# A change to a kernel

A Trainium2 kernel in raw Bass. Each change is traced through the code before it is run; then its result is given, and at the end why.

## The inputs

From the reference program:

~~~python
kernel_name = 'mk_gnn_resnorm_d1_gnn_r8_069b1b'
_drawn_inputs = setup_inputs
def setup_inputs(seed: int=0):
    np.random.seed(seed)
    _w = jnp.asarray
    def _rec_inputs():
        import jax
        import jax.numpy as jnp
        _gk = jax.random.key(seed)
        x = -0.000202 + 1 * jax.random.normal(jax.random.fold_in(_gk, 1), (12500, 64), jnp.float32)
        src = jax.random.randint(jax.random.fold_in(_gk, 2), (400000,), 0, 12500, jnp.int32)
        dst = jnp.minimum((12500 * jax.random.uniform(jax.random.fold_in(_gk, 3), (400000,)) ** 2.0).astype(jnp.int32), 99999)
        _o = jnp.argsort(dst, stable=True)
        src = src[_o]
        dst = dst[_o]
        edge_attr_41 = -0.000138925 + 0.999911 * jax.random.normal(jax.random.fold_in(_gk, 12), (400000, 41), jnp.float32)
        return (x, src, dst, edge_attr_41)
    x, src, dst, edge_attr_41 = _rec_inputs()
    def _L0_gnn_setup():
        import jax, jax.numpy as jnp
        import numpy as np
        N_NODES = 12500
        N_EDGES = 150000
        NODE_F = 64
        EDGE_F = 41
        EPS = 1e-05
        def _bn(x, gamma, beta):
            m = x.mean(axis=0)
            v = x.var(axis=0)
            return gamma * (x - m) * jax.lax.rsqrt(v + EPS) + beta
        key = jax.random.key(seed)
        ks = jax.random.split(key, 12)
        cat = 2 * NODE_F + EDGE_F
        return {'node_feats': jax.random.normal(ks[0], (N_NODES, NODE_F), dtype=jnp.float32), 'edge_feats': jax.random.normal(ks[1], (N_EDGES, EDGE_F), dtype=jnp.float32), 'src': jax.random.randint(ks[2], (N_EDGES,), 0, N_NODES, dtype=jnp.int32), 'dst': jax.random.randint(ks[3], (N_EDGES,), 0, N_NODES, dtype=jnp.int32), 'W1': jax.random.normal(ks[4], (NODE_F, cat), dtype=jnp.float32) / np.sqrt(cat), 'b1': jnp.zeros((NODE_F,), dtype=jnp.float32), 'W2': jax.random.normal(ks[5], (NODE_F, cat), dtype=jnp.float32) / np.sqrt(cat), 'b2': jnp.zeros((NODE_F,), dtype=jnp.float32), 'g1': jnp.ones((NODE_F,), dtype=jnp.float32), 'bt1': jnp.zeros((NODE_F,), dtype=jnp.float32), 'g2': jnp.ones((NODE_F,), dtype=jnp.float32), 'bt2': jnp.zeros((NODE_F,), dtype=jnp.float32), 'g3': jnp.ones((NODE_F,), dtype=jnp.float32), 'bt3': jnp.zeros((NODE_F,), dtype=jnp.float32)}
    _L0_gnn_all = _L0_gnn_setup()
    _L0_gnn_in = {k: v for k, v in _L0_gnn_all.items() if k in ('W1', 'b1', 'W2', 'b2', 'g1', 'bt1', 'g2', 'bt2', 'g3', 'bt3')}
    del _L0_gnn_all
    return {'x': x, 'src': src, 'dst': dst, 'edge_attr_41': edge_attr_41, 'L0_gnn_W1': _L0_gnn_in['W1'], 'L0_gnn_b1': _L0_gnn_in['b1'], 'L0_gnn_W2': _L0_gnn_in['W2'], 'L0_gnn_b2': _L0_gnn_in['b2'], 'L0_gnn_g1': _L0_gnn_in['g1'], 'L0_gnn_bt1': _L0_gnn_in['bt1'], 'L0_gnn_g2': _L0_gnn_in['g2'], 'L0_gnn_bt2': _L0_gnn_in['bt2'], 'L0_gnn_g3': _L0_gnn_in['g3'], 'L0_gnn_bt3': _L0_gnn_in['bt3']}
def setup_inputs(seed=0):
    import zlib
    import numpy as np
    out = dict(_drawn_inputs(seed))
    spreads = {'L0_gnn_b1': (0.0, 0.8),
     'L0_gnn_b2': (0.0, 0.1),
     'L0_gnn_g1': (1.0, 0.6),
     'L0_gnn_bt1': (0.0, 0.8),
     'L0_gnn_g2': (1.0, 0.6),
     'L0_gnn_bt2': (0.0, 0.8),
     'L0_gnn_g3': (1.0, 0.2),
     'L0_gnn_bt3': (0.0, 0.1)}
    factors = {}
    for name, (base, spread) in spreads.items():
        noise = np.random.default_rng([zlib.crc32(name.encode()), seed]).standard_normal(out[name].shape)
        drawn = base * np.exp(spread * noise) if base else spread * noise
        out[name] = jnp.asarray(drawn.astype(out[name].dtype))
    for name, factor in factors.items():
        out[name] = (out[name] * factor).astype(out[name].dtype)
    return out
~~~

## The kernel

This version passes the check below. Parts that the changes do not touch are left out, as marked.

~~~python
import concourse.bass as bass
from concourse import mybir
from contextlib import ExitStack
NODES, EDGES, D, EF = 12500, 400000, 64, 41
P = 128
TS = 8
SUP = TS * P
SR = 4
COLS = SUP // 2
RC = SR * COLS
TILES = EDGES // P
ROUNDS = -(-EDGES // (SR * SUP))
SUPERS = ROUNDS * SR
ALL_TILES = SUPERS * TS
PAD_EDGES = SUPERS * SUP
LAST = TILES // TS
LAST_TILES = TILES - LAST * TS
NB = -(-NODES // P)
PAD_NODES = NB * P
GT = 4
GROUPS = ALL_TILES // GT
WIN = 64
AGG_COLS = PAD_NODES + 2 * WIN
XT_COLS = -(-NB // 16) * 8 * P
KF = 112
EPS = 1e-5
# ... lines 27 to 29 left out
ALU = mybir.AluOpType
ACT = mybir.ActivationFunctionType
AX = mybir.AxisListType
Y_MAX = 40.0
EXP_MAX = 1e18
FB = 7
HB = 9
HG = 3
EB = 3
PARTS = 3
def real_tiles(s):
    return max(0, min(TS, TILES - s * TS))
def gnn_kernel(nc, xT, xn, src_cols, dst_cols, dst_rows, edgeT, w_edge, w_dst, params, wcol,
               ident_in, fold_in, nodecol_in, iota_in, out):
    ctx = ExitStack()
    with ctx:
        def sb(name, shape, dt=f32, c=ctx):
            return c.enter_context(nc.sbuf_tensor(name, shape, dt))
        def pb(name, shape, c, dt=f32):
            return c.enter_context(nc.psum_tensor(name, shape, dt))
        def sem(name, c=ctx):
            return c.enter_context(nc.semaphore(name))
        z_dram = nc.dram_tensor("z_dram", [ROUNDS, P, RC], f32).ap()
        gmin_dram = nc.dram_tensor("gmin_dram", [ROUNDS, GROUPS // ROUNDS], i32).ap()
        gmax_dram = nc.dram_tensor("gmax_dram", [ROUNDS, GROUPS // ROUNDS], i32).ap()
        blk_dram = nc.dram_tensor("blk_dram", [ROUNDS, SR, 2], i32).ap()
        span_dram = nc.dram_tensor("span_dram", [ROUNDS, 1], i32).ap()
        ident = sb("ident", [P, P])
        fold = sb("fold", [P, P])
        par = sb("par", [P, 6])
        wc = sb("wc", [P, 1])
        gmin_row = sb("gmin_row", [1, GROUPS], i32)
        gmax_row = sb("gmax_row", [1, GROUPS], i32)
        span_row = sb("span_row", [1, ROUNDS], i32)
        span_top = sb("span_top", [1, 1], i32)
        dst_rel = sb("dst_rel", [P, ALL_TILES])
        coef1 = sb("coef1", [P, 2])
        coef2 = sb("coef2", [P, 2])
        stats = sb("stats", [P, LAST + 1, 6])
        iota = sb("iota", [P, WIN])
        high_y = sb("high_y", [1, 1], i32)
        c1 = ExitStack()
        with c1:
# ... lines 73 to 94 left out
            G = sb("G", [P, SR, TS, D], f32, c1)
# ... lines 96 to 111 left out
            KB = COLS // D
# ... lines 113 to 123 left out
            @b1.gpsimd
            def _(pool):
                def body(r, first, last):
                    for q in range(SR):
                        if not first:
                            pool.wait_ge(g_turned, r * SR + q - SR + 1)
                        pool.wait_ge(src_in[q], (r + 1) * 16)
                        pool.sem_inc(passed, 1)
                        for t in range(TS):
                            nc.gpsimd.indirect_dma_start(
                                out=G[:, q, t, :], out_offset=None, in_=xn,
                                in_offset=bass.IndirectOffsetOnAxis(ap=src_ix[:, q, t:t + 1], axis=0),
                            ).then_inc(gathered[q], 16)
                rounds(pool, body)
            @b1.sync
            def _(sp):
                def load_src(r, q, first):
                    if not first:
                        sp.wait_ge(gathered[q], r * (16 * TS))
                    sp.dma_start(src_ix[:, q, :], src_cols[bass.ds(r * SR + q, 1), :, :].rearrange(
                        "o p t -> (o p) t")).then_inc(src_in[q], 16)
                for q in range(SR):
                    load_src(0, q, True)
                sp.dma_start(dst_r[:], dst_rows).then_inc(s_dr, 16)
                sp.dma_start(w_d[:], w_dst).then_inc(s_x, 16)
                sp.dma_start(xT_s[:], xT).then_inc(s_x, 16)
                for t, s in ((ident, ident_in), (w_e, w_edge), (nodecol, nodecol_in), (fold, fold_in),
                             (par, params), (wc, wcol), (iota, iota_in)):
                    sp.dma_start(t[:], s).then_inc(s_c, 16)
                sp.dma_start(dst_c[:], dst_cols).then_inc(s_dc, 16)
                sp.wait_ge(rng, 6)
                sp.dma_start(blk_dram, bs[:]).then_inc(s_tab, 16)
                sp.dma_start(gmin_dram, gm[:, 0, :]).then_inc(s_tab, 16)
                sp.dma_start(gmax_dram, gm[:, 1, :]).then_inc(s_tab, 16)
                sp.dma_start(span_dram, span[:]).then_inc(s_tab, 16)
                sp.wait_ge(s_tab, 64)
                for t, s, e in ((blk_row, blk_dram, "r s t -> (r s t)"), (gmin_row, gmin_dram, "r g -> (r g)"),
                                (gmax_row, gmax_dram, "r g -> (r g)"), (span_row, span_dram, "r o -> (r o)")):
                    sp.dma_start(t[:], s.rearrange(e)[None, :]).then_inc(s_row, 16)
                sp.dma_start(gmin_b[:], gmin_dram.rearrange("r g -> (r g)").partition_broadcast(P)
                             ).then_inc(s_gb, 16)
                def body(r, first, last):
                    for q in range(SR):
                        s = r * SR + q
                        if not first:
                            load_src(r, q, False)
                            sp.wait_ge(z_done, s - SR + 1)
                        sp.dma_start(xe[D:KF, q, :], edgeT[bass.ds(s, 1), :, :].rearrange("o k e -> (o k) e")
                                     ).then_inc(edge_in[q], 16)
                        if not first:
                            sp.wait_ge(counted, s - SR + 1)
                            sp.sem_inc(passed, 1)
                        sp.dma_start(dst_b[:, q, :],
                                     dst_rows[bass.ds(r, 1), q * SUP:(q + 1) * SUP].rearrange(
                                         "o e -> (o e)").partition_broadcast(P)).then_inc(dst_in[q], 16)
                rounds(sp, body)
            @b1.vector
            def _(dve):
# ... lines 182 to 239 left out
                def body(r, first, last):
                    for q in range(SR):
# ... lines 242 to 247 left out
                        if not last or s < LAST:
                            nc.vector.bn_stats(stats[:, bass.ds(s, 1), :], zt[:, q, :]).then_inc(counted, 1)
                        elif s == LAST:
                            low, high = min(GT, LAST_TILES) * P, max(0, LAST_TILES - GT) * P
                            nc.vector.bn_stats(stats[0:D, s, :], zt[0:D, q, 0:low])
                            nc.vector.bn_stats(stats[D:P, s, :], zt[D:P, q, 0:high]).then_inc(counted, 1)
                marks(0, 0)
                dve.wait_ge(s_gb, 16)
                dve.wait_ge(s_dc, 16)
                nc.vector.tensor_tensor(dst_rel[:].rearrange("p (g t) -> p g t", t=GT),
                                        dst_c[:].rearrange("p (g t) -> p g t", t=GT),
                                        gmin_b[:].rearrange("p (g o) -> p g o", o=1).to_broadcast(
                                            [P, GROUPS, GT]), ALU.subtract).then_inc(rel_done, 1)
                rounds(dve, body)
            @b1.tensor
            def _(pe):
                pe.wait_ge(s_x, 32)
                for i, (b0, n) in enumerate(banks):
                    if i >= SR:
                        pe.wait_ge(less_one, i - SR + 1)
                    for k in range(n):
                        o, col = i % 2, i // 2 * KB + k
                        m = nc.tensor.matmul(ps_z[i % SR][:, k * D:(k + 1) * D],
                                             xT_s[o * D:(o + 1) * D, col * P:(col + 1) * P],
                                             w_d[o * D:(o + 1) * D, :], start=True, stop=True)
                    m.then_inc(pd_mm, 1)
                pe.wait_ge(less_one, len(banks))
                pe.wait_ge(zeroed, 1)
                pe.wait_ge(s_row, 64)
                pe.wait_ge(s_c, 112)
                pe.sem_inc(one_used, 1)
                seen = pe.alloc_register("marks_seen")
                pe.reg_mov(seen, 0)
                def from_dst(r, q, early):
                    s = r * SR + q
                    z = ps_z[q]
                    lo, hi = super_blocks(pe, s)
                    if not early:
                        pe.wait_ge(zt_ready, s - SR + 1)
                    for o in range(2):
                        nc.tensor.matmul(z[o * D:(o + 1) * D, :], zero[:, 0:D], zero[:], start=True, stop=False)
                    with pe.Fori(lo, hi + 1):
                        pe.reg_add(seen, seen, 1)
                        pe.wait_ge(one_ready, pe.snap(seen, min_val=1))
                        for part in range(PARTS):
                            for o in range(2):
                                m = nc.tensor.matmul(z[o * D:(o + 1) * D, :], pd_cur[:, q % 2, part, :],
                                                     one_t[:, q % 2, o * COLS:(o + 1) * COLS],
                                                     start=False, stop=False)
                        m.then_inc(one_used, 1)
                def body(r, first, last):
                    for q in range(SR):
                        s = r * SR + q
                        if not first or q >= 2:
                            pe.wait_ge(xe_ready, s - 1)
                        pe.wait_ge(gathered[q], (r + 1) * (16 * TS))
                        pe.sem_inc(passed, 1)
                        for t in range(TS):
                            m = nc.tensor.transpose(ps_x[q % 2][:, t * P:(t + 1) * P], G[:, q, t, :], ident[:])
                        m.then_inc(g_turned, 1)
                        if q + 1 < SR:
                            from_dst(r, q + 1, first)
                        elif not last:
                            from_dst(r + 1, 0, False)
                        pe.wait_ge(xe_ready, s + 1)
                        pe.wait_ge(edge_in[q], (r + 1) * 16)
                        for o in range(2):
                            m = nc.tensor.matmul(ps_z[q][o * D:(o + 1) * D, :], w_e[:],
                                                 xe[:, q, o * COLS:(o + 1) * COLS], start=False, stop=True)
                        m.then_inc(z_done, 1)
                from_dst(0, 0, True)
                rounds(pe, body)
            @b1.scalar
            def _(act):
                for i in range(len(banks) + 2):
                    if i < len(banks):
                        b0, n = banks[i]
                        act.wait_ge(pd_mm, i + 1)
                        nc.scalar.copy(pd[:, b0:b0 + n, 0, :],
                                       ps_z[i % SR][:, 0:n * D].rearrange("p (b d) -> p b d", d=D)
                                       ).then_inc(first_part, 1)
                    if 1 <= i <= len(banks):
                        j = i - 1
                        b0, n = banks[j]
                        act.wait_ge(less_one, j + 1)
                        nc.scalar.copy(pd[:, b0:b0 + n, 1, :],
                                       rest1[:, j % 2, 0:n * D].rearrange("p (b d) -> p b d", d=D)
                                       ).then_inc(second_part, 1)
                    if i >= 2:
                        j = i - 2
                        b0, n = banks[j]
                        act.wait_ge(less_two, j + 1)
                        nc.scalar.copy(pd[:, b0:b0 + n, 2, :],
                                       rest2[:, j % 2, 0:n * D].rearrange("p (b d) -> p b d", d=D)
                                       ).then_inc(third_part, 1)
                def body(r, first, last):
                    for q in range(SR):
                        s = r * SR + q
                        act.wait_ge(g_turned, s + 1)
                        if not first:
                            act.wait_ge(z_done, s - SR + 1)
                        nc.scalar.copy(xe[0:D, q, :], ps_x[q % 2][:]).then_inc(xe_ready, 1)
                        act.wait_ge(z_done, s + 1)
                        if not first:
                            act.wait_ge(z_out[q], r * 16)
                            act.wait_ge(counted, s - SR + 1)
                        nc.scalar.copy(zt[:, q, :], ps_z[q][:]).then_inc(zt_ready, 1)
                        act.wait_ge(zt_ready, s + 1)
                        act.dma_start(z_dram[bass.ds(r, 1), :, q * COLS:(q + 1) * COLS].rearrange(
                            "o p c -> (o p) c"), zt[:, q, :]).then_inc(z_out[q], 16)
                rounds(act, body)
                for q in range(SR):
                    act.wait_ge(z_out[q], ROUNDS * 16)
        def coefficients(name, coef, gamma, beta, bound=None):
            c = ExitStack()
            with c:
                v = sb(name + "_v", [P, 14], f32, c)
                top = sb(name + "_top", [1, 1], f32, c)
                ps = pb(name + "_ps", [P, 2], c)
                ps_b = pb(name + "_ps_b", [1, P], c)
                done, summed, rooted = sem(name + "_done", c), sem(name + "_summed", c), sem(name + "_rooted", c)
                blk = c.enter_context(nc.Block())
                @blk.vector
                def _(dve):
                    n = [0]
                    def then(i):
                        n[0] += 1
                        i.then_inc(done, 1)
                        dve.wait_ge(done, n[0])
                    nc.vector.memset(v[:, 2:14], 0.0)
                    then(nc.vector.bn_aggr(v[:, 0:2], stats[:].rearrange("p s k -> p (s k)")))
                    then(nc.vector.tensor_tensor(v[:, 2:3], v[:, 0:1], wc[:], ALU.mult))
                    dve.wait_ge(summed, 1)
                    then(nc.vector.tensor_copy(v[:, 3:4], ps[:, 0:1]))
                    then(nc.vector.tensor_tensor(v[:, 4:5], v[:, 0:1], v[:, 3:4], ALU.subtract))
                    then(nc.vector.tensor_tensor(v[:, 5:6], v[:, 4:5], v[:, 4:5], ALU.mult))
                    then(nc.vector.tensor_tensor(v[:, 6:7], v[:, 5:6], v[:, 1:2], ALU.add))
                    then(nc.vector.tensor_tensor(v[:, 7:8], v[:, 6:7], wc[:], ALU.mult))
                    dve.wait_ge(summed, 2)
                    then(nc.vector.tensor_scalar(v[:, 8:9], ps[:, 1:2], EPS, None, ALU.add))
                    dve.wait_ge(rooted, 1)
                    then(nc.vector.reciprocal(v[:, 10:11], v[:, 9:10]))
                    then(nc.vector.tensor_tensor(coef[:, 0:1], v[:, 10:11], par[:, gamma:gamma + 1], ALU.mult))
                    then(nc.vector.tensor_tensor(v[:, 11:12], v[:, 3:4], coef[:, 0:1], ALU.mult))
                    then(nc.vector.tensor_tensor(coef[:, 1:2], par[:, beta:beta + 1], v[:, 11:12], ALU.subtract))
                    if bound is not None:
                        then(nc.vector.tensor_tensor(v[:, 12:13], coef[:, 0:1], coef[:, 1:2], ALU.add))
                        then(nc.vector.tensor_tensor(v[:, 13:14], v[:, 12:13], coef[:, 1:2], ALU.max))
                        dve.wait_ge(summed, 3)
                        then(nc.vector.tensor_reduce(top[:], ps_b[:], AX.X, ALU.max))
                        then(nc.vector.tensor_scalar(bound[:], top[:], Y_MAX, None, ALU.is_gt))
                @blk.tensor
                def _(pe):
                    pe.wait_ge(done, 2)
                    nc.tensor.matmul(ps[:, 0:1], fold[:], v[:, 2:3], start=True, stop=True).then_inc(summed, 1)
                    pe.wait_ge(done, 7)
                    nc.tensor.matmul(ps[:, 1:2], fold[:], v[:, 7:8], start=True, stop=True).then_inc(summed, 1)
                    if bound is not None:
                        pe.wait_ge(done, 14)
                        nc.tensor.matmul(ps_b[:], v[:, 13:14], ident[:], start=True, stop=True).then_inc(summed, 1)
                @blk.scalar
                def _(act):
                    act.wait_ge(done, 8)
                    nc.scalar.activation(v[:, 9:10], v[:, 8:9], ACT.Sqrt).then_inc(rooted, 1)
        coefficients("bn1", coef1, 0, 1)
        GROUPS_OF_ROUNDS = ROUNDS // FB
        def in_turns(eng, body):
            body(0, True, False)
            with eng.Fori(FB, (GROUPS_OF_ROUNDS - 1) * FB - FB + 1, FB) as r0:
                body(r0, False, False)
            body((GROUPS_OF_ROUNDS - 1) * FB, False, True)
        c2 = ExitStack()
        with c2:
# ... lines 421 to 425 left out
            def _(sp):
                def body(r0, first, last):
                    for k in range(FB):
                        if not first:
                            sp.wait_ge(f_counted, r0 + k - FB + 1)
                        sp.dma_start(fz[:, k, :], z_dram[bass.ds(r0 + k, 1), :, :].rearrange(
                            "o p c -> (o p) c")).then_inc(z_in[k], 16)
                in_turns(sp, body)
            @b2.scalar
            def _(act):
                def body(r0, first, last):
                    for k in range(FB):
                        act.wait_ge(z_in[k], (r0 // FB) * 16 + 16)
                        nc.scalar.activation(fz[:, k, :], fz[:, k, :], ACT.Sigmoid, bias=coef1[:, 1:2],
                                             scale=coef1[:, 0:1]).then_inc(f_ready, 1)
                in_turns(act, body)
            @b2.vector
            def _(dve):
                nc.vector.tensor_reduce(span_top[:], span_row[:], AX.X, ALU.max)
                def body(r0, first, last):
                    for k in range(FB):
                        dve.wait_ge(f_ready, r0 + k + 1)
                        for q in range(SR):
                            s = (r0 + k) * SR + q
                            v = fz[:, k, q * COLS:(q + 1) * COLS]
                            if not last or s < LAST:
                                m = nc.vector.bn_stats(stats[:, bass.ds(s, 1), :], v)
                            elif s == LAST:
                                low, high = min(GT, LAST_TILES) * P, max(0, LAST_TILES - GT) * P
                                nc.vector.bn_stats(stats[0:D, s, :], v[0:D, 0:low])
                                m = nc.vector.bn_stats(stats[D:P, s, :], v[D:P, 0:high])
                        m.then_inc(f_counted, 1)
                in_turns(dve, body)
        coefficients("bn2", coef2, 2, 3, high_y)
        agg = sb("agg", [P, AGG_COLS])
        c3 = ExitStack()
        YC = RC // 4
        with c3:
# ... lines 464 to 478 left out
            UNITS = -(-TILES // (2 * TS))
            UG = 2 * TS // GT
# ... lines 481 to 503 left out
            def _(sp):
                def body(r0, n, first, last):
                    for k in range(n):
                        if not first:
                            sp.wait_ge(h_turned, (r0 + k - HB) * 2 + 2)
                        sp.dma_start(f[:, k, :], z_dram[bass.ds(r0 + k, 1), :, :].rearrange(
                            "o p c -> (o p) c")).then_inc(z_in[k], 16)
                in_bodies(sp, body)
            @b3.scalar
            def _(act):
                high = is_high(act)
                def sigmoids(r0, k0, k1):
                    for k in range(k0, k1):
                        act.wait_ge(z_in[k], (r0 // HB) * 16 + 16)
                        nc.scalar.activation(f[:, k, :], f[:, k, :], ACT.Sigmoid, bias=coef1[:, 1:2],
                                             scale=coef1[:, 0:1]).then_inc(sig_done, 1)
                def logs(r0, k0, k1, first):
                    nc.scalar.preload_act_table_set("natural_log_exp_and_others")
                    for k in range(k0, k1):
                        r = r0 + k
                        s = k % EB
                        act.wait_ge(sig_done, r + 1)
                        if not (first and k < EB):
                            act.wait_ge(h_done, r - EB + 1)
                        nc.scalar.activation(e[:, s, :], f[:, k, :], ACT.Exp, bias=coef2[:, 1:2],
                                             scale=coef2[:, 0:1]).then_inc(exp_done, 1)
                        with act.If(high > 0):
                            act.wait_ge(clamped, r + 1)
                            act.sem_inc(passed3, 1)
                        act.wait_ge(exp_done, r + 1)
                        nc.scalar.activation(e[:, s, :], e[:, s, :], ACT.Ln, bias=1.0).then_inc(ln_done, 1)
                def body(r0, n, first, last):
                    if first:
                        sigmoids(r0, 0, HG)
                    for k0 in range(0, n, HG):
                        ahead = k0 + HG
                        if ahead < n:
                            sigmoids(r0, ahead, min(ahead + HG, n))
                        elif not last:
                            sigmoids(r0 + HB, 0, HG)
                        logs(r0, k0, min(ahead, n), first)
                in_bodies(act, body)
            @b3.gpsimd
            def _(pool):
                high = is_high(pool)
                def body(r0, n, first, last):
                    for k in range(n):
                        r = r0 + k
                        with pool.If(high > 0):
                            pool.wait_ge(sp_done, r + 1)
                            pool.sem_inc(passed3, 1)
                        pool.wait_ge(ln_done, r + 1)
                        nc.gpsimd.tensor_tensor(f[:, k, :], e[:, k % EB, :], f[:, k, :],
                                                ALU.mult).then_inc(h_done, 1)
                in_bodies(pool, body)
            @b3.vector
            def _(dve):
                nc.vector.memset(agg[:], 0.0).then_inc(added, 2)
                extra = dve.alloc_register("extra_windows")
                dve.reg_mov(extra, 0)
# ... lines 564 to 627 left out
                def softplus(r, k):
                    s = k % EB
                    with dve.If(high > 0):
                        dve.wait_ge(exp_done, r + 1)
                        nc.vector.tensor_scalar(e[:, s, :], e[:, s, :], EXP_MAX, None, ALU.min).then_inc(clamped, 1)
                        dve.wait_ge(ln_done, r + 1)
                        dve.sem_inc(passed3, 1)
# ... lines 635 to 663 left out
            def _(pe):
                extra = pe.alloc_register("extra_windows_pe")
                pe.reg_mov(extra, 0)
                wide = any_wide(pe)
                def turn(r, half, low, slot):
                    if not is_unit(r, half, low):
                        return
                    if half == 0:
                        pe.wait_ge(h_done, r + 1)
                    if low >= 1:
                        pe.wait_ge(ht_ready, r * 2 + half - 1)
                    for j in range(2 * GT):
                        col = half * 2 * COLS + j * P
                        m = nc.tensor.transpose(ps_h[half][:, j * P:(j + 1) * P],
                                                f[:, slot, col:col + P], ident[:])
                    m.then_inc(h_turned, 1)
                def sum_up(r, half, low):
                    if not is_unit(r, half, low):
                        return
                    u = r * 2 + half
                    pe.wait_ge(ht_ready, u + 1)
                    pe.wait_ge(oh_ready, u + 1)
                    if low >= 1:
                        pe.wait_ge(added, (u - 1) * UG + 2)
                    for g in range(UG):
                        n = tiles_in(u, g)
                        rows = slice(g % 2 * D, g % 2 * D + D)
                        for t in range(n):
                            m = nc.tensor.matmul(ps_a[half][rows, g // 2 * WIN:(g // 2 + 1) * WIN],
                                                 ht[:, half, g // 2 * GT + t, g % 2, :],
                                                 oh[:, half, g * GT + t, :], start=(t == 0), stop=(t == n - 1))
                    m.then_inc(summed, 1)
                    with pe.If(wide > WIN - 1), pe.If(is_wide(pe, r) > WIN - 1):
                        for g in range(UG):
                            n = tiles_in(u, g)
                            if not n:
                                continue
                            rows = slice(g % 2 * D, g % 2 * D + D)
                            lo, hi = group_range(pe, u * UG + g)
                            with pe.Fori(lo + WIN, hi + 1, WIN):
                                pe.reg_add(extra, extra, 1)
                                pe.wait_ge(more_oh, pe.snap(extra, min_val=1))
                                for t in range(n):
                                    m = nc.tensor.matmul(ps_e[rows, 0:WIN],
                                                         ht[:, half, g // 2 * GT + t, g % 2, :],
                                                         ohx[:, t, :], start=(t == 0), stop=(t == n - 1))
                                m.then_inc(more_sum, 1)
                        pe.nop()
                def body(r0, n, first, last):
                    for k in range(n):
                        for half in range(2):
                            unit = (r0 + k, half, k if first else HB)
                            turn(*unit, k)
                            sum_up(*before(*unit))
                in_bodies(pe, body)
                sum_up(ROUNDS - 1, 1, ROUNDS - 1)
        c4 = ExitStack()
        with c4:
            x_s = sb("x_s", [P, NB, D], f32, c4)
            v = sb("v", [P, NB, D], f32, c4)
            w = sb("w", [P, NB, D], f32, c4)
            NS = -(-NODES // COLS)
            st = sb("st", [P, NS, 6], f32, c4)
            k3 = sb("k3", [P, 8], f32, c4)
            w_scale = sb("w_scale", [P, D], f32, c4)
            w_shift = sb("w_shift", [P, D], f32, c4)
            ones = sb("ones", [P, P], f32, c4)
            ln = sb("ln", [P, 5, NB], f32, c4)
            KB = COLS // D
            banks = [(b, min(KB, NB - b)) for b in range(0, NB, KB)]
            pieces = [(0, 4), (4, 8), (8, 11), (11, len(banks))]
            spans = [(banks[a][0], banks[b - 1][0] + banks[b - 1][1]) for a, b in pieces]
            ps_s = [pb(f"ps_s{i}", [P, COLS], c4) for i in range(2)]
            ps_n = [pb(f"ps_n{i}", [P, COLS], c4) for i in range(4)]
            (x_in, cleared, o_out, folded, read, d, root, scaled, turned, copied, centred, squared, spread,
             rooted, inverted, normed) = (
                sem(n, c4) for n in ("x_in", "cleared", "o_out", "folded", "read4", "d4", "root4", "scaled",
                                     "turned4", "copied4", "centred", "squared", "spread", "rooted",
                                     "inverted", "normed"))
            b4 = c4.enter_context(nc.Block())
            FULL = NODES // P
            def wide(a, b0, b1):
                return a[:, b0:b1].rearrange("p (b o) -> p b o", o=1).to_broadcast([P, b1 - b0, D])
            @b4.sync
            def _(sp):
                sp.dma_start(x_s[:, 0:FULL, :], xn[0:FULL * P, :].rearrange("(b p) d -> p b d", p=P)).then_inc(x_in, 16)
                sp.wait_ge(cleared, 1)
                sp.dma_start(x_s[0:NODES - FULL * P, FULL, :], xn[FULL * P:NODES, :]).then_inc(x_in, 16)
                for i, (b0, b1) in enumerate(spans):
                    sp.wait_ge(normed, i + 1)
                    e = min(b1, FULL)
                    sp.dma_start(out[b0 * P:e * P, :].rearrange("(b p) d -> p b d", p=P),
                                 v[:, b0:e, :]).then_inc(o_out, 16)
                sp.dma_start(out[FULL * P:NODES, :], v[0:NODES - FULL * P, FULL, :]).then_inc(o_out, 16)
                sp.wait_ge(o_out, 16 * len(spans) + 16)
            @b4.gpsimd
            def _(pool):
                nc.gpsimd.memset(x_s[64:P, FULL, :], 0.0).then_inc(cleared, 1)
                pool.wait_ge(cleared, 1)
                nc.gpsimd.memset(ones[:], 1.0).then_inc(cleared, 1)
                for i, (b0, b1) in enumerate(spans):
                    pool.wait_ge(inverted, i + 1)
                    nc.gpsimd.tensor_tensor(v[:, b0:b1, :], v[:, b0:b1, :], wide(ln[:, 4, :], b0, b1),
                                            ALU.mult).then_inc(normed, 1)
            @b4.scalar
            def _(act):
                act.wait_ge(d, 3)
                nc.scalar.activation(k3[:, 3:4], k3[:, 2:3], ACT.Sqrt).then_inc(root, 1)
                for i, (b0, b1) in enumerate(spans):
                    act.wait_ge(centred, i + 1)
                    nc.scalar.activation(w[:, b0:b1, :], v[:, b0:b1, :], ACT.Square).then_inc(squared, 1)
                    act.wait_ge(spread, 2 * i + 2)
                    nc.scalar.activation(ln[:, 3, b0:b1], ln[:, 2, b0:b1], ACT.Sqrt).then_inc(rooted, 1)
            @b4.tensor
            def _(pe):
                for j in range(NS):
                    if j >= 2:
                        pe.wait_ge(read, j - 1)
                    n = min(COLS, NODES - j * COLS)
                    nc.tensor.matmul(ps_s[j % 2][:, 0:n], fold[:], agg[:, j * COLS:j * COLS + n],
                                     start=True, stop=True).then_inc(folded, 1)
                pe.wait_ge(scaled, 2)
                pe.wait_ge(cleared, 2)
                for i, (b0, n) in enumerate(banks):
                    if i >= 4:
                        pe.wait_ge(copied, i - 3)
                    for k in range(n):
                        o = ps_n[i % 4][:, k * D:(k + 1) * D]
                        nc.tensor.matmul(o, agg[:, (b0 + k) * P:(b0 + k + 1) * P], w_scale[:],
                                         start=True, stop=False)
                        m = nc.tensor.matmul(o, ones[:], w_shift[:], start=False, stop=True)
                    m.then_inc(turned, 1)
            @b4.vector
            def _(dve):
                n_done = [0]
                def then(i):
                    n_done[0] += 1
                    i.then_inc(d, 1)
                    dve.wait_ge(d, n_done[0])
                for j in range(NS):
                    dve.wait_ge(folded, j + 1)
                    nc.vector.bn_stats(st[:, j, :], ps_s[j % 2][:, 0:min(COLS, NODES - j * COLS)]).then_inc(read, 1)
                dve.wait_ge(read, NS)
                then(nc.vector.bn_aggr(k3[:, 0:2], st[:].rearrange("p s k -> p (s k)")))
                then(nc.vector.tensor_scalar(k3[:, 2:3], k3[:, 1:2], EPS, None, ALU.add))
                then(nc.vector.memset(k3[:, 7:8], 1.0 / 2))
                dve.wait_ge(root, 1)
                then(nc.vector.reciprocal(k3[:, 4:5], k3[:, 3:4]))
                then(nc.vector.tensor_tensor(k3[:, 5:6], k3[:, 4:5], par[:, 4:5], ALU.mult))
                nc.vector.tensor_scalar(w_scale[:], fold[:, 0:D], k3[:, 5:6], None, ALU.mult).then_inc(scaled, 1)
                then(nc.vector.tensor_tensor(k3[:, 6:7], k3[:, 0:1], k3[:, 5:6], ALU.mult))
                then(nc.vector.tensor_tensor(k3[:, 6:7], par[:, 5:6], k3[:, 6:7], ALU.subtract))
                nc.vector.tensor_scalar(w_shift[:], fold[:, 0:D], k3[:, 6:7], k3[:, 7:8],
                                        ALU.mult, ALU.mult).then_inc(scaled, 1)
                dve.wait_ge(x_in, 32)
                def residual(i):
                    b0, n = banks[i]
                    dve.wait_ge(turned, i + 1)
                    nc.vector.scalar_tensor_tensor(
                        w[:, b0:b0 + n, :].rearrange("p b d -> p (b d)"),
                        x_s[:, b0:b0 + n, :].rearrange("p b d -> p (b d)"), 2.0,
                        ps_n[i % 4][:, 0:n * D], ALU.mult, ALU.add).then_inc(copied, 1)
                def centre(p):
                    b0, b1 = spans[p]
                    dve.wait_ge(copied, pieces[p][1])
                    then(nc.vector.tensor_reduce(ln[:, 0, b0:b1], w[:, b0:b1, :], AX.X, ALU.add))
                    then(nc.vector.tensor_scalar(ln[:, 1, b0:b1], ln[:, 0, b0:b1], 1.0 / D, None, ALU.mult))
                    nc.vector.tensor_tensor(v[:, b0:b1, :], w[:, b0:b1, :], wide(ln[:, 1, :], b0, b1),
                                            ALU.subtract).then_inc(centred, 1)
                def variance(p):
                    b0, b1 = spans[p]
                    dve.wait_ge(squared, p + 1)
                    nc.vector.tensor_reduce(ln[:, 0, b0:b1], w[:, b0:b1, :], AX.X, ALU.add).then_inc(spread, 1)
                    dve.wait_ge(spread, 2 * p + 1)
                    nc.vector.tensor_scalar(ln[:, 2, b0:b1], ln[:, 0, b0:b1], 1.0 / D, EPS,
                                            ALU.mult, ALU.add).then_inc(spread, 1)
                def invert(p):
                    b0, b1 = spans[p]
                    dve.wait_ge(rooted, p + 1)
                    nc.vector.reciprocal(ln[:, 4, b0:b1], ln[:, 3, b0:b1]).then_inc(inverted, 1)
                for p in range(len(pieces) + 1):
                    if p < len(pieces):
# ... lines 846 to 853 left out
def kernel(x, src, dst, edge_attr_41, L0_gnn_W1, L0_gnn_b1, L0_gnn_W2, L0_gnn_b2, L0_gnn_g1, L0_gnn_bt1,
# ... lines 855 to 873 left out
    w_edge[D:D + EF] = w1[:, 2 * D:].T
    w_edge[D + EF] = np.asarray(L0_gnn_b1)
    low = (TILES // TS * GT + min(GT, LAST_TILES)) * P
    share = np.array([low / EDGES] * D + [(EDGES - low) / EDGES] * D, f).reshape(P, 1)
    k = np.arange(P)
    arrays = {
        "xT": xT, "xn": x, "src_cols": np.ascontiguousarray(src_p.reshape(SUPERS, TS, P).transpose(0, 2, 1)),
# ... lines 881 to 889 left out
    args = [nc.dram_tensor(n, a.shape, mybir.dt.from_np(a.dtype), kind="ExternalInput").ap()
            for n, a in arrays.items()]
    args.append(nc.dram_tensor("out", (NODES, D), f32, kind="ExternalOutput").ap())
# ... lines 893 to 896 left out
~~~

## The check

Each version is built for the chip and then run in the instruction-level simulator with its race detector on. The run must end, and the outputs must be finite and agree with the reference within bounds. A version can fail by a data race, a semaphore race, a deadlock, NaN or inf, wrong values, a read of memory that it has not written, or a refusal by the build. The simulator fills memory that was never written with NaN and refuses most reads of bytes that still belong to an earlier tile.

## Change 1, to the kernel above

~~~diff
--- before.py
+++ after.py
@@ -57,7 +57,7 @@
         ident = sb("ident", [P, P])
         fold = sb("fold", [P, P])
         par = sb("par", [P, 6])
-        wc = sb("wc", [P, 1])
+        wc = sb("wc", [P, 2])
         gmin_row = sb("gmin_row", [1, GROUPS], i32)
         gmax_row = sb("gmax_row", [1, GROUPS], i32)
         span_row = sb("span_row", [1, ROUNDS], i32)
@@ -65,6 +65,7 @@
         dst_rel = sb("dst_rel", [P, ALL_TILES])
         coef1 = sb("coef1", [P, 2])
         coef2 = sb("coef2", [P, 2])
+        coef3 = sb("coef3", [P, 2])
         stats = sb("stats", [P, LAST + 1, 6])
         iota = sb("iota", [P, WIN])
         high_y = sb("high_y", [1, 1], i32)
@@ -358,7 +359,7 @@
                 rounds(act, body)
                 for q in range(SR):
                     act.wait_ge(z_out[q], ROUNDS * 16)
-        def coefficients(name, coef, gamma, beta, bound=None):
+        def coefficients(name, coef, gamma, beta, stats, share, bound=None):
             c = ExitStack()
             with c:
                 v = sb(name + "_v", [P, 14], f32, c)
@@ -376,13 +377,13 @@
                         dve.wait_ge(done, n[0])
                     nc.vector.memset(v[:, 2:14], 0.0)
                     then(nc.vector.bn_aggr(v[:, 0:2], stats[:].rearrange("p s k -> p (s k)")))
-                    then(nc.vector.tensor_tensor(v[:, 2:3], v[:, 0:1], wc[:], ALU.mult))
+                    then(nc.vector.tensor_tensor(v[:, 2:3], v[:, 0:1], share, ALU.mult))
                     dve.wait_ge(summed, 1)
                     then(nc.vector.tensor_copy(v[:, 3:4], ps[:, 0:1]))
                     then(nc.vector.tensor_tensor(v[:, 4:5], v[:, 0:1], v[:, 3:4], ALU.subtract))
                     then(nc.vector.tensor_tensor(v[:, 5:6], v[:, 4:5], v[:, 4:5], ALU.mult))
                     then(nc.vector.tensor_tensor(v[:, 6:7], v[:, 5:6], v[:, 1:2], ALU.add))
-                    then(nc.vector.tensor_tensor(v[:, 7:8], v[:, 6:7], wc[:], ALU.mult))
+                    then(nc.vector.tensor_tensor(v[:, 7:8], v[:, 6:7], share, ALU.mult))
                     dve.wait_ge(summed, 2)
                     then(nc.vector.tensor_scalar(v[:, 8:9], ps[:, 1:2], EPS, None, ALU.add))
                     dve.wait_ge(rooted, 1)
@@ -409,7 +410,7 @@
                 def _(act):
                     act.wait_ge(done, 8)
                     nc.scalar.activation(v[:, 9:10], v[:, 8:9], ACT.Sqrt).then_inc(rooted, 1)
-        coefficients("bn1", coef1, 0, 1)
+        coefficients("bn1", coef1, 0, 1, stats, wc[:, 0:1])
         GROUPS_OF_ROUNDS = ROUNDS // FB
         def in_turns(eng, body):
             body(0, True, False)
@@ -456,7 +457,7 @@
                                 m = nc.vector.bn_stats(stats[D:P, s, :], v[D:P, 0:high])
                         m.then_inc(f_counted, 1)
                 in_turns(dve, body)
-        coefficients("bn2", coef2, 2, 3, high_y)
+        coefficients("bn2", coef2, 2, 3, stats, wc[:, 0:1], high_y)
         agg = sb("agg", [P, AGG_COLS])
         c3 = ExitStack()
         YC = RC // 4
@@ -717,81 +718,125 @@
                             sum_up(*before(*unit))
                 in_bodies(pe, body)
                 sum_up(ROUNDS - 1, 1, ROUNDS - 1)
+        HALF = NODES // 2
+        HBLOCKS = -(-HALF // P)
+        FULL = HALF // P
+        REST = HALF - FULL * P
+        NS = -(-HALF // COLS)
+        total = sb("total", [P, HBLOCKS * P])
+        x_s = sb("x_s", [P, 2 * HBLOCKS, D])
+        st = sb("st", [P, NS, 6])
+        x_in, cleared = sem("x_in"), sem("cleared")
+        def of_half(a, b0, b1, h):
+            return a[:, b0:b1, :].rearrange("p (j h) d -> p j h d", h=2)[:, :, h, :]
+        c5 = ExitStack()
+        with c5:
+            ps_s = [pb(f"ps_s{i}", [P, COLS], c5) for i in range(4)]
+            folded, counted4, moved = sem("folded", c5), sem("counted4", c5), sem("moved", c5)
+            b5 = c5.enter_context(nc.Block())
+            def width(j):
+                return min(COLS, HALF - j * COLS)
+            @b5.gpsimd
+            def _(pool):
+                nc.gpsimd.memset(x_s[96:P, 2 * FULL:, :], 0.0).then_inc(cleared, 1)
+                pool.wait_ge(cleared, 1)
+                nc.gpsimd.memset(total[:, HALF:], 0.0).then_inc(cleared, 1)
+            @b5.sync
+            def _(sp):
+                for h in range(2):
+                    n0 = HALF * h
+                    sp.dma_start(of_half(x_s, 0, 2 * FULL, h), xn[n0:n0 + FULL * P, :].rearrange(
+                        "(b p) d -> p b d", p=P)).then_inc(x_in, 16)
+                sp.wait_ge(cleared, 1)
+                for h in range(2):
+                    n0 = HALF * h + FULL * P
+                    sp.dma_start(x_s[0:REST, 2 * FULL + h, :], xn[n0:n0 + REST, :]).then_inc(x_in, 16)
+            @b5.tensor
+            def _(pe):
+                for j in range(NS):
+                    if j >= 4:
+                        pe.wait_ge(counted4, j - 3)
+                        pe.wait_ge(moved, j - 3)
+                    for h in range(2):
+                        c = HALF * h + j * COLS
+                        m = nc.tensor.matmul(ps_s[j % 4][h * D:h * D + D, 0:width(j)], fold[:, 0:D],
+                                             agg[:, c:c + width(j)], start=True, stop=True)
+                    m.then_inc(folded, 1)
+            @b5.vector
+            def _(dve):
+                for j in range(NS):
+                    dve.wait_ge(folded, j + 1)
+                    if j >= 1:
+                        dve.wait_ge(moved, j)
+                    nc.vector.bn_stats(st[:, j, :], ps_s[j % 4][:, 0:width(j)]).then_inc(counted4, 1)
+            @b5.scalar
+            def _(act):
+                for j in range(NS):
+                    act.wait_ge(folded, j + 1)
+                    nc.scalar.copy(total[:, j * COLS:j * COLS + width(j)],
+                                   ps_s[j % 4][:, 0:width(j)]).then_inc(moved, 1)
+        coefficients("bn3", coef3, 4, 5, st, wc[:, 1:2])
         c4 = ExitStack()
         with c4:
-            x_s = sb("x_s", [P, NB, D], f32, c4)
-            v = sb("v", [P, NB, D], f32, c4)
-            w = sb("w", [P, NB, D], f32, c4)
-            NS = -(-NODES // COLS)
-            st = sb("st", [P, NS, 6], f32, c4)
-            k3 = sb("k3", [P, 8], f32, c4)
-            w_scale = sb("w_scale", [P, D], f32, c4)
-            w_shift = sb("w_shift", [P, D], f32, c4)
-            ones = sb("ones", [P, P], f32, c4)
-            ln = sb("ln", [P, 5, NB], f32, c4)
+            v = sb("v", [P, 2 * HBLOCKS, D], f32, c4)
+            w = sb("w", [P, 2 * HBLOCKS, D], f32, c4)
+            ln = sb("ln", [P, 5, 2 * HBLOCKS], f32, c4)
             KB = COLS // D
-            banks = [(b, min(KB, NB - b)) for b in range(0, NB, KB)]
+            banks = [(b, min(KB, 2 * HBLOCKS - b)) for b in range(0, 2 * HBLOCKS, KB)]
             pieces = [(0, 4), (4, 8), (8, 11), (11, len(banks))]
             spans = [(banks[a][0], banks[b - 1][0] + banks[b - 1][1]) for a, b in pieces]
-            ps_s = [pb(f"ps_s{i}", [P, COLS], c4) for i in range(2)]
             ps_n = [pb(f"ps_n{i}", [P, COLS], c4) for i in range(4)]
-            (x_in, cleared, o_out, folded, read, d, root, scaled, turned, copied, centred, squared, spread,
-             rooted, inverted, normed) = (
-                sem(n, c4) for n in ("x_in", "cleared", "o_out", "folded", "read4", "d4", "root4", "scaled",
-                                     "turned4", "copied4", "centred", "squared", "spread", "rooted",
-                                     "inverted", "normed"))
+            (o_out, normalised, d, turned, copied, centred, squared, spread, rooted, inverted, normed) = (
+                sem(n, c4) for n in ("o_out", "normalised", "d4", "turned4", "copied4", "centred", "squared",
+                                     "spread", "rooted", "inverted", "normed"))
             b4 = c4.enter_context(nc.Block())
-            FULL = NODES // P
             def wide(a, b0, b1):
                 return a[:, b0:b1].rearrange("p (b o) -> p b o", o=1).to_broadcast([P, b1 - b0, D])
             @b4.sync
             def _(sp):
-                sp.dma_start(x_s[:, 0:FULL, :], xn[0:FULL * P, :].rearrange("(b p) d -> p b d", p=P)).then_inc(x_in, 16)
-                sp.wait_ge(cleared, 1)
-                sp.dma_start(x_s[0:NODES - FULL * P, FULL, :], xn[FULL * P:NODES, :]).then_inc(x_in, 16)
                 for i, (b0, b1) in enumerate(spans):
                     sp.wait_ge(normed, i + 1)
-                    e = min(b1, FULL)
-                    sp.dma_start(out[b0 * P:e * P, :].rearrange("(b p) d -> p b d", p=P),
-                                 v[:, b0:e, :]).then_inc(o_out, 16)
-                sp.dma_start(out[FULL * P:NODES, :], v[0:NODES - FULL * P, FULL, :]).then_inc(o_out, 16)
-                sp.wait_ge(o_out, 16 * len(spans) + 16)
+                    e = min(b1, 2 * FULL)
+                    for h in range(2):
+                        n0 = HALF * h
+                        sp.dma_start(out[n0 + b0 // 2 * P:n0 + e // 2 * P, :].rearrange("(b p) d -> p b d", p=P),
+                                     of_half(v, b0, e, h)).then_inc(o_out, 16)
+                for h in range(2):
+                    n0 = HALF * h + FULL * P
+                    sp.dma_start(out[n0:n0 + REST, :], v[0:REST, 2 * FULL + h, :]).then_inc(o_out, 16)
+                sp.wait_ge(o_out, 32 * len(spans) + 32)
             @b4.gpsimd
             def _(pool):
-                nc.gpsimd.memset(x_s[64:P, FULL, :], 0.0).then_inc(cleared, 1)
-                pool.wait_ge(cleared, 1)
-                nc.gpsimd.memset(ones[:], 1.0).then_inc(cleared, 1)
                 for i, (b0, b1) in enumerate(spans):
                     pool.wait_ge(inverted, i + 1)
                     nc.gpsimd.tensor_tensor(v[:, b0:b1, :], v[:, b0:b1, :], wide(ln[:, 4, :], b0, b1),
                                             ALU.mult).then_inc(normed, 1)
             @b4.scalar
             def _(act):
-                act.wait_ge(d, 3)
-                nc.scalar.activation(k3[:, 3:4], k3[:, 2:3], ACT.Sqrt).then_inc(root, 1)
-                for i, (b0, b1) in enumerate(spans):
-                    act.wait_ge(centred, i + 1)
+                def normalise(i):
+                    b0, n = banks[i]
+                    t = total[:, b0 // 2 * P:(b0 + n) // 2 * P]
+                    nc.scalar.activation(t, t, ACT.Identity, bias=coef3[:, 1:2],
+                                         scale=coef3[:, 0:1]).then_inc(normalised, 1)
+                for i in range(*pieces[0]):
+                    normalise(i)
+                for p, (b0, b1) in enumerate(spans):
+                    if p + 1 < len(spans):
+                        for i in range(*pieces[p + 1]):
+                            normalise(i)
+                    act.wait_ge(centred, p + 1)
                     nc.scalar.activation(w[:, b0:b1, :], v[:, b0:b1, :], ACT.Square).then_inc(squared, 1)
-                    act.wait_ge(spread, 2 * i + 2)
+                    act.wait_ge(spread, 2 * p + 2)
                     nc.scalar.activation(ln[:, 3, b0:b1], ln[:, 2, b0:b1], ACT.Sqrt).then_inc(rooted, 1)
             @b4.tensor
             def _(pe):
-                for j in range(NS):
-                    if j >= 2:
-                        pe.wait_ge(read, j - 1)
-                    n = min(COLS, NODES - j * COLS)
-                    nc.tensor.matmul(ps_s[j % 2][:, 0:n], fold[:], agg[:, j * COLS:j * COLS + n],
-                                     start=True, stop=True).then_inc(folded, 1)
-                pe.wait_ge(scaled, 2)
-                pe.wait_ge(cleared, 2)
                 for i, (b0, n) in enumerate(banks):
+                    pe.wait_ge(normalised, i + 1)
                     if i >= 4:
                         pe.wait_ge(copied, i - 3)
-                    for k in range(n):
-                        o = ps_n[i % 4][:, k * D:(k + 1) * D]
-                        nc.tensor.matmul(o, agg[:, (b0 + k) * P:(b0 + k + 1) * P], w_scale[:],
-                                         start=True, stop=False)
-                        m = nc.tensor.matmul(o, ones[:], w_shift[:], start=False, stop=True)
+                    for k in range(n // 2):
+                        c = (b0 // 2 + k) * P
+                        m = nc.tensor.transpose(ps_n[i % 4][:, k * P:(k + 1) * P], total[:, c:c + P], ident[:])
                     m.then_inc(turned, 1)
             @b4.vector
             def _(dve):
@@ -800,22 +845,7 @@
                     n_done[0] += 1
                     i.then_inc(d, 1)
                     dve.wait_ge(d, n_done[0])
-                for j in range(NS):
-                    dve.wait_ge(folded, j + 1)
-                    nc.vector.bn_stats(st[:, j, :], ps_s[j % 2][:, 0:min(COLS, NODES - j * COLS)]).then_inc(read, 1)
-                dve.wait_ge(read, NS)
-                then(nc.vector.bn_aggr(k3[:, 0:2], st[:].rearrange("p s k -> p (s k)")))
-                then(nc.vector.tensor_scalar(k3[:, 2:3], k3[:, 1:2], EPS, None, ALU.add))
-                then(nc.vector.memset(k3[:, 7:8], 1.0 / 2))
-                dve.wait_ge(root, 1)
-                then(nc.vector.reciprocal(k3[:, 4:5], k3[:, 3:4]))
-                then(nc.vector.tensor_tensor(k3[:, 5:6], k3[:, 4:5], par[:, 4:5], ALU.mult))
-                nc.vector.tensor_scalar(w_scale[:], fold[:, 0:D], k3[:, 5:6], None, ALU.mult).then_inc(scaled, 1)
-                then(nc.vector.tensor_tensor(k3[:, 6:7], k3[:, 0:1], k3[:, 5:6], ALU.mult))
-                then(nc.vector.tensor_tensor(k3[:, 6:7], par[:, 5:6], k3[:, 6:7], ALU.subtract))
-                nc.vector.tensor_scalar(w_shift[:], fold[:, 0:D], k3[:, 6:7], k3[:, 7:8],
-                                        ALU.mult, ALU.mult).then_inc(scaled, 1)
-                dve.wait_ge(x_in, 32)
+                dve.wait_ge(x_in, 64)
                 def residual(i):
                     b0, n = banks[i]
                     dve.wait_ge(turned, i + 1)
@@ -874,7 +904,7 @@
     w_edge[D:D + EF] = w1[:, 2 * D:].T
     w_edge[D + EF] = np.asarray(L0_gnn_b1)
     low = (TILES // TS * GT + min(GT, LAST_TILES)) * P
-    share = np.array([low / EDGES] * D + [(EDGES - low) / EDGES] * D, f).reshape(P, 1)
+    share = np.array([[low / EDGES, 0.5]] * D + [[(EDGES - low) / EDGES, 0.5]] * D, f)
     k = np.arange(P)
     arrays = {
         "xT": xT, "xn": x, "src_cols": np.ascontiguousarray(src_p.reshape(SUPERS, TS, P).transpose(0, 2, 1)),
~~~

### Trace

1. The hunks, in order.
- `wc` widens to [P, 2]; `coef3` [P, 2] is new.
- `coefficients` gains `stats` and `share`; the bn1 and bn2 calls pass the old `stats` and `wc[:, 0:1]`.
- New persistent `total`, `x_s`, `st`, `x_in`, `cleared`, and the helper `of_half`.
- New block b5: `ps_s` with four banks, semaphores `folded`, `counted4`, `moved`. It has two pool memsets, four sync loads, 26 matmuls, DVE statistics and ACT copies.
- New call `coefficients("bn3", coef3, 4, 5, st, wc[:, 1:2])`.
- Block b4: `k3`, `w_scale`, `w_shift`, `ones` go; ACT normalises `total` in place, PE transposes it, outputs are stored per half, and DVE waits `x_in` 64.
- Host: `share` becomes a [128, 2] array.

2. Sizes. HALF = 6250, HBLOCKS = 49, FULL = 48, REST = 106, NS = 13, and `width(12)` = 106. `total` has 49*128 = 6272 columns, or 25,088 B. `x_s`, `v` and `w` each have 98*64 fp32, also 25,088 B. With `agg` at 12,672*4 = 50,688 B that is 151,040 B. `dst_rel` 12,544, `stats` 9,384, `gmin_row` and `gmax_row` 6,272 and small tensors bring it to about 183,000 B, well below about 208 KiB. Space closes.

3. Is every byte of `x_s` written before DVE reads it? `of_half(x_s, 0, 96, h)` is [128, 48, 64] and matches 6144 rows of `xn`. Tail blocks 96 and 97 get zeros on partitions 96..127, then rows 0..105 by DMA after `sp.wait_ge(cleared, 1)`. That covers all 128 partitions, with the overlap on 96..105 ordered. Four loads give 64, and `dve.wait_ge(x_in, 64)` takes only the full sum, so no early completion can satisfy it. The semaphore outlives the blocks because it is on `ctx`.

4. Is `total` complete? ACT copies columns 0..6249 (12*512 + 106), and Pool clears 6250..6271. The ranges are disjoint. Readers are in b4, past the end of b5 and of the bn3 block, the same kind of boundary over which `stats` passes from b1 to bn1.

5. Matmuls in b5. For h = 0 the output is partitions 0..63, for h = 1 it is 64..127, both `start=True` in one bank. The Trainium skill's PSUM page clears written-bits per bank and 32-partition quadrant, so the second start does not touch the first half's quadrants. The stationary `fold[:, 0:D]` has K = 128 and M = 64. The removed code multiplied `agg` by `fold[:, 0:D]` scaled and summed over all partitions, so it adds the two halves per feature. Columns for h = 1, j = 12 are 12394..12499, inside `agg`.

6. Reuse of a `ps_s` bank by PE. At j = 4 PE writes bank 0 after `counted4` >= 1 and `moved` >= 1; at j = 12 it needs 9 of each, which are readers of j = 8. Both readers are covered.

7. The two readers of one bank: does anything keep them apart? DVE: `dve.wait_ge(folded, j + 1)`, then for j >= 1 `dve.wait_ge(moved, j)`, then `bn_stats(... ps_s[j % 4] ...)`. ACT: `act.wait_ge(folded, j + 1)`, then `nc.scalar.copy(total..., ps_s[j % 4] ...)`.
- Trip 0: both need only `folded` >= 1. Both read bank 0, all four quadrants, 512 columns.
- Trip 1: DVE needs `folded` >= 2 and `moved` >= 1, so ACT's copy 0 is finished. ACT's copy 1 needs `folded` >= 2 and follows copy 0. Both may be on bank 1.
- Trip 6: DVE needs `moved` >= 6, which is the end of copy 5; ACT moves to copy 6 at that moment. Both are on bank 2.
- Trip 12: the same on bank 0, with 106 columns.
The wait `moved` >= j orders DVE behind the copy of the previous bank. Ordering on the same bank would need `moved` >= j + 1 at DVE, or a `counted4` wait at ACT, and ACT has none. So `bn_stats` j and copy j are unordered for every j.

8. Is a read against a read harmless? By values alone it would be. The Trainium skill's PSUM page counts read against read by ScalarE and VectorE in the same bank and quadrant as a collision; on the chip it raises an error and mostly returns wrong data. The two accesses here share the bank and all quadrants, and start after the same semaphore event at j = 0. The overlap is the natural schedule, since no other instruction stands ahead of either in b5.

9. A comparison with other printed readers: in b1, ACT copies `ps_z[q]` to `zt` and DVE takes statistics from `zt` in SBUF, so that bank has a single reader of the finished sum. In the removed b4 only DVE read `ps_s`. The paired reading is new with this change.

10. bn3 arithmetic. `st` holds 13 records of six with counts 512 and 106, the same kind of uneven last count as before (212). Each partition half has 6250 nodes, so weight 0.5 is exact. Folding gives the mean, and the between-half term plus variance times 0.5 gives the variance. `par` columns 4 and 5 have to agree on both halves; the old `w_scale` and `w_shift` used them on all 128 partitions. The lines that build the parameter array are left out.

11. b4 layout. Thirteen banks: twelve with n = 8, the last (96, 2). For k the transpose writes columns k*128 + h*64 + d, which is block b0 + 2k + h in the flat view of `w`, matching `x_s`. The last one reads 6144..6271. PE waits `normalised` i + 1, and from i = 4 also `copied` i - 3. ACT normalises pieces 0 and 1 before `centred` 1, then one piece ahead. DVE's final loop is partly left out; one piece of lookahead is available to it.

12. Outputs. Spans are (0,32), (32,64), (64,88), (88,98); the last is cut to e = 96. Eight span stores plus two tails give 160, equal to 32*4 + 32. Rows per half cover 0..6143 and 6144..6249. The pad rows stay finite and are not stored.

13. Weighing. Layout, counts and initialisation close. The fault that stands is step 7: ACT and DVE read the same PSUM bank in every trip with nothing between them, first at j = 0. It is met before bn3 and b4. The remaining doubt is whether the check objects to two readers, since the bytes themselves are not changed by either. The forecast is a PSUM bank conflict between `nc.scalar.copy` and `bn_stats` on `ps_s[0]`.

Verdict before the run: it fails with a data race (chance of passing: 30 in 100).

### Result

The version failed with a data race.

~~~text
PsumBankConflict: PSUM bank conflict (core 0): Activation READ(ps_s0) and the earlier DVE READ(ps_s0) both use PSUM bank 0, partitions 0-31, and nothing orders them: the earlier instruction is DVE instruction #3004 and engine Activation is only synchronized with DVE instructions through #3003.
Prior Instruction I-29116 : DVE BNStats wait:S[folded]>=1 out=[dt.float32@st_set:[[78, 128], [1, 6]]] in=[dt.float32@ps_s0_set:[[512, 128], [1, 512]]]  update:S[counted4]++1
Current Instruction I-29156 : ACT TensorCopy wait:S[folded]>=1 out=[dt.float32@total_set:[[6272, 128], [1, 512]]] in=[dt.float32@ps_s0_set:[[512, 128], [1, 512]]]  update:S[moved]++1
~~~

## Trying a fix

Step 7 found this fault: Activation's READ of `ps_s0`, `nc.scalar.copy` with `wait:S[folded]>=1`, and DVE instruction #3004, `bn_stats` with the same wait, meet unordered in bank 0. A wait at ACT for `counted4` of `j + 1` orders every copy behind its own statistics.

~~~diff
--- before.py
+++ after.py
@@ -774,4 +774,5 @@
                 for j in range(NS):
                     act.wait_ge(folded, j + 1)
+                    act.wait_ge(counted4, j + 1)
                     nc.scalar.copy(total[:, j * COLS:j * COLS + width(j)],
                                    ps_s[j % 4][:, 0:width(j)]).then_inc(moved, 1)
~~~

Copy j now follows `bn_stats` j, and `bn_stats` j + 1 follows copy j through `moved`. The chain has no cycle: DVE needs copy j - 1, which needs only `counted4` j. PE reuses a bank after both readers, as before, and no space total changes. The remaining risk lies behind this block, in bn3 and b4, where the left-out DVE loop must need at most one piece of lookahead. Chance of passing: 90 in 100.

The patched version passed the check.

The pass confirms that the wait for `counted4` cures the conflict in the simulator; the patched version was not run on a chip. It gives up the overlap of the two reads of one trip, and with `dve.wait_ge(moved, j)` kept, the readers alternate. Copy j - 1 also waits for `folded` j, but `bn_stats` j - 1 waited for that count first, so `counted4` j already implies it. The forecast's lookahead remark guessed at left-out lines. Moving DVE's own wait to `moved` of `j + 1` was another place.

## Why change 1 failed

The rule is in the message and in the Trainium skill's PSUM page: two engines on one bank and quadrant collide, read against read included. Before the change only DVE read `ps_s`, and PE waited for `read` before it wrote a bank again, so no second reader needed ordering.

A chip would be harmed if the reads overlap: the page measured ScalarE and VectorE reads of one bank and quadrant raising PSUM_COLLISION and mostly returning wrong data. This kernel itself was not run on one.

The trace in hindsight. Step 7 decided it, with step 8 supplying the read-against-read rule. The space sum (151,040 B, then about 183,000 B), the 160 for `o_out` and the 6250 columns per half all recount. The result settles the doubt of step 13 about whether the check objects to two readers: it does. The patched version keeps the layout, weights and stores of steps 10 to 12, so its pass supports them in the simulator. Step 10 on `par` and step 11 on DVE's final loop rested partly on left-out lines.

To carry over. When a change lets a second engine access a quadrant of a PSUM bank, a read as much as a write, check for waits that order the two accesses to that same bank and quadrant; here the wait on the previous trip's copy covers a different bank.
